# A change to a kernel

A Trainium2 kernel in raw Bass. Each change is traced through the code before it is run; then its result is given, and at the end why.

## The inputs

From the reference program:

~~~python
kernel_name = 'mk_decoder_postln_d4_seqx_r4_60b82e'
~~~

The reference program's inputs, by name, type and shape:

~~~text
x: float32 [8, 100, 256]
ctx_1024: float32 [8, 361, 256]
mask_SxS_bc0: bool [100, 100]
mask_Bx1xSxS2_ik0: int32 [8, 1, 100, 361]
L0_attn_Wq: float32 [256, 256]
L0_attn_Wk: float32 [256, 256]
L0_attn_Wv: float32 [256, 256]
L0_attn_Wo: float32 [256, 256]
L0_xattn_Wq: float32 [256, 256]
L0_xattn_bq: float32 [256]
L0_xattn_Wk: float32 [256, 256]
L0_xattn_bk: float32 [256]
L0_xattn_Wv: float32 [256, 256]
L0_xattn_bv: float32 [256]
L0_xattn_Wp: float32 [256, 256]
L0_xattn_bp: float32 [256]
L0_ffn_weight: float32 [256, 256]
L0_ffn_ln_gamma: float32 [256]
L0_ffn_ln_beta: float32 [256]
L1_attn_w_in: float32 [1024, 256]
L1_attn_w_conv: float32 [512, 1, 4]
L1_attn_w_xproj: float32 [96, 512]
L1_attn_w_dt: float32 [512, 64]
L1_attn_b_dt: float32 [512]
L1_attn_A_log: float32 [512, 16]
L1_attn_D: float32 [512]
L1_attn_w_out: float32 [256, 512]
L1_xattn_Wq: float32 [256, 1024]
L1_xattn_bq: float32 [1024]
L1_xattn_Wk: float32 [256, 1024]
L1_xattn_bk: float32 [1024]
L1_xattn_Wv: float32 [256, 1024]
L1_xattn_bv: float32 [1024]
L1_xattn_Wo: float32 [1024, 256]
L1_xattn_bo: float32 [256]
L1_ffn_wq: float32 [256, 256]
L1_ffn_wk: float32 [256, 256]
L1_ffn_wv: float32 [256, 256]
L1_ffn_wp: float32 [256, 256]
L1_ffn_wo: float32 [256, 256]
L1_ffn_ln1_g: float32 [256]
L1_ffn_ln1_b: float32 [256]
L1_ffn_ln2_g: float32 [256]
L1_ffn_ln2_b: float32 [256]
L1_ffn_sel_w: float32 [256, 32]
L1_ffn_keys: float32 [32, 256, 128]
L1_ffn_values: float32 [32, 128, 256]
L2_attn_norm_w: float32 [256]
L2_attn_Wq: float32 [256, 256]
L2_attn_Wk: float32 [256, 256]
L2_attn_Wv: float32 [256, 256]
L2_attn_Wbeta: float32 [8, 256]
L2_attn_bbeta: float32 [8]
L2_attn_Wig: float32 [8, 256]
L2_attn_big: float32 [8]
L2_attn_Wog: float32 [8, 256]
L2_attn_bog: float32 [8]
L2_attn_Wout: float32 [256, 256]
L2_attn_bout: float32 [256]
L2_xattn_Wq: float32 [256, 256]
L2_xattn_Wk: float32 [256, 256]
L2_xattn_Wv: float32 [256, 256]
L2_xattn_hist_W: float32 [256, 512]
L2_xattn_hist_b: float32 [512]
L2_xattn_hist_ln_g: float32 [512]
L2_xattn_hist_ln_b: float32 [512]
L2_xattn_ctx_W1: float32 [512, 128]
L2_xattn_ctx_b1: float32 [128]
L2_xattn_ctx_W2: float32 [128, 1]
L2_xattn_ctx_b2: float32 [1]
L2_xattn_kg_W1: float32 [512, 256]
L2_xattn_kg_b1: float32 [256]
L2_xattn_kg_ln_g: float32 [256]
L2_xattn_kg_ln_b: float32 [256]
L2_xattn_kg_W2: float32 [256, 144]
L2_xattn_kg_b2: float32 [144]
L2_xattn_proj_W: float32 [256, 256]
L2_xattn_proj_b: float32 [256]
L2_ffn_gate_w: float32 [15, 256]
L2_ffn_fc1_w: float32 [15, 512, 256]
L2_ffn_fc1_b: float32 [15, 512]
L2_ffn_geglu_mult: float32 [15, 256]
L2_ffn_fc2_w: float32 [15, 256, 256]
L2_ffn_fc2_b: float32 [15, 256]
L2_ffn_s_fc1_w: float32 [1024, 256]
L2_ffn_s_fc1_b: float32 [1024]
L2_ffn_s_geglu_mult: float32 [512]
L2_ffn_s_fc2_w: float32 [256, 512]
L2_ffn_s_fc2_b: float32 [256]
L3_attn_wqk: float32 [256, 256]
L3_attn_wov: float32 [256, 256]
L3_xattn_W_q: float32 [256, 256]
L3_xattn_W_k: float32 [256, 256]
L3_xattn_W_v: float32 [256, 256]
L3_xattn_W_o: float32 [256, 256]
L3_ffn_g_shared: float32 [256]
L3_ffn_W1_s: float32 [2, 256, 1024]
L3_ffn_b1_s: float32 [2, 1024]
L3_ffn_W2_s: float32 [2, 1024, 256]
L3_ffn_b2_s: float32 [2, 256]
L3_ffn_g_routed: float32 [256]
L3_ffn_W1_r: float32 [8, 256, 1024]
L3_ffn_b1_r: float32 [8, 1024]
L3_ffn_W2_r: float32 [8, 1024, 256]
L3_ffn_b2_r: float32 [8, 256]
L3_ffn_centroids: float32 [256, 8]
~~~

## The kernel

This version passes the check below. Parts that the changes do not touch are left out, as marked.

~~~python
from collections import namedtuple
from contextlib import ExitStack, contextmanager
import numpy as np
import concourse.bass as bass
import concourse.mybir as mybir
F32 = mybir.dt.float32
F32R = mybir.dt.float32r
I32 = mybir.dt.int32
U8 = mybir.dt.uint8
ALU = mybir.AluOpType
ACT = mybir.ActivationFunctionType
AX = mybir.AxisListType
B, S, D = 8, 100, 256
KEYS = 361
# ... lines 15 to 17 left out
KROWS = 121
# ... lines 19 to 21 left out
TURN = 4
# ... lines 23 to 38 left out
def norm_sum_vector(dve, st, s, y, x_b, bias, j=0):
# ... lines 40 to 47 left out
def norm_stats_vector(dve, st, s, j=0):
# ... lines 49 to 51 left out
def normalise_vector(dve, st, s, j=0, gain=None, shift=None):
# ... lines 53 to 63 left out
def rstd_pool(pool, st, s, j=0, eps=1e-5):
# ... lines 65 to 68 left out
def store_pool(pool, st, s, x_b, j=0):
    pool.wait_ge(s.xnew_ready, j + 1)
    pool.tensor_copy(x_b, st.xnew[:, j, :]).then_inc(s.x_stored, 1)
def turn_tensor(pe, st, s, bank, j=0):
# ... lines 73 to 76 left out
def store_scalar(act, st, s, bank, xt_b, j=0):
    act.wait_ge(s.xnew_turned, j + 1)
    act.activation(xt_b, st.ps[:, bank, 0:KT * S].rearrange("p (k t) -> p k t", k=KT), ACT.Copy)
def attention(nc, st, name, heads, hd, cross, w, bias=None, plus_one=False, mask=None, mask_dram=None,
              rope=None, xT=None, inner=None, bd=None, conv=None):
# ... lines 82 to 96 left out
    masked = mask is not None or mask_dram is not None or bd is not None or conv is not None
# ... lines 98 to 127 left out
    with ExitStack() as ctx:
        def sb(n, shape, dt=F32):
            return ctx.enter_context(nc.sbuf_tensor(f"{name}_{n}", shape, dt))
# ... lines 131 to 142 left out
        bd_cur = sb("bd_cur", [S, 2, heads, S]) if bd is not None else None
# ... lines 144 to 151 left out
        with stage_sems(nc, ["buffers_cleared"]) as s, nc.Block() as block:
# ... lines 153 to 162 left out
        with nc.Fori(0, B // TURN) as turn, stage_sems(nc, sems + NORM_SEMS) as s, nc.Block() as block:
            batch = lambda j: turn * TURN + j
            side_copied = [s.side_copied0, s.side_copied1]
            def wait_copied(eng, items):
                for bank in (0, 1):
                    n = max([place[x] // 2 + 1 for x in items if place[x] % 2 == bank], default=0)
                    if n:
                        eng.wait_ge(side_copied[bank], n)
# ... lines 171 to 184 left out
            def _(sp):
                for j in range(TURN):
                    if mask_dram is not None:
                        if j >= 2:
                            sp.wait_ge(s.mask_ready, j - 1)
                        sp.dma_start(mask_i[:, j % 2, :], mask_dram[batch(j)]).then_inc(s.mask_loaded, 16)
                        sp.wait_ge(s.mask_loaded, 16 * (j + 1))
                    if bd is not None:
                        if j >= 2:
                            sp.wait_ge(s.masked_ready, (j - 1) * groups)
                        sp.dma_start(bd_cur[:, j % 2], bd(batch(j))).then_inc(s.bd_loaded, 16)
                        sp.wait_ge(s.bd_loaded, 16 * (j + 1))
# ... lines 197 to 261 left out
            def _(pe):
                def issue(x):
# ... lines 264 to 280 left out
                    elif kind == "v":
                        t, col = part
                        rows = min(krows, nk - t * krows)
                        src = ctx_cur if cross else xcur
                        for k in range(KT):
                            last = pe.matmul(st.ps[0:rows, bank, 0:vw], src[:, j, k, t * krows:t * krows + rows], w.v[:, k, col:col + vw],
# ... lines 287 to 371 left out
            def _(act):
                def copy_out(x):
# ... lines 374 to 389 left out
                    elif kind == "v":
                        t, col = part
                        rows = min(krows, nk - t * krows)
                        step = act.activation(vals[0:rows, j % nv, t, col:col + vw], st.ps[0:rows, bank, 0:vw], ACT.Copy)
# ... lines 394 to 428 left out
            def _(dve):
                def copy_out(x):
# ... lines 431 to 440 left out
                    elif kind == "v":
                        t, col = part
                        rows = min(krows, nk - t * krows)
                        dve.tensor_tensor(vals[0:rows, j % nv, t, col:col + vw], st.ps[0:rows, bank, 0:vw], bias["v"][0:rows, col:col + vw],
# ... lines 445 to 473 left out
                def maxima(n):
# ... lines 475 to 479 left out
                    rows = score_tile(n)
                    if masked:
                        if n >= 2:
                            dve.wait_ge(s.exp_done, (n - 1) * pg)
                        if bd is not None:
# ... lines 485 to 494 left out
                        dve.tensor_tensor(s_sb[:, n % 2], rows, m, ALU.add).then_inc(s.masked_ready, 1)
                        dve.wait_ge(s.masked_ready, n + 1)
                        rows = s_sb[:, n % 2]
                    dve.tensor_reduce(nmax[:, j, g * pg:(g + 1) * pg], rows, AX.X, ALU.max, negate=True).then_inc(s.max_ready, 1)
# ... lines 499 to 536 left out
def l0_ffn(nc, st, dram):
    QB, EPS, LN_EPS = 128.0, 1e-5, 1e-3
    ROUND = 12582912.0
    wt = st.w["f2w"]
    with ExitStack() as ctx:
        def sb(n, shape, dt=F32):
            return ctx.enter_context(nc.sbuf_tensor(f"l0f_{n}", shape, dt))
# ... lines 544 to 550 left out
        with stage_sems(nc, ["ones_set", "wabs_ready", "wsum_ready", "beta_step", "stats_done", "mv_done",
                             "vareps_done", "rstd_done", "norm_done", "affine_done", "absmax_ready", "gmax_ready",
                             "g_step", "xq_done", "wq_step"]) as s, nc.Block() as block:
# ... lines 554 to 606 left out
        with nc.Fori(0, B // TURN) as turn, stage_sems(nc, ["cur_ready", "cur_turned", "curT_ready"] + NORM_SEMS) as s, nc.Block() as block:
# ... lines 608 to 647 left out
def l1_attn(nc, st, dram):
    DIN, NS, R, TAPS = 512, 16, 64, 4
# ... lines 650 to 658 left out
    with ExitStack() as ctx:
        def sb(n, shape, dt=F32):
            return ctx.enter_context(nc.sbuf_tensor(f"l1a_{n}", shape, dt))
# ... lines 662 to 665 left out
        with ExitStack() as ctx2:
            def sb2(n, shape, dt=F32):
                return ctx2.enter_context(nc.sbuf_tensor(f"l1a_{n}", shape, dt))
# ... lines 669 to 671 left out
            with stage_sems(nc, ["hpad_zero", "proj_ready", "hs_raw", "gate_done", "conv_step", "hs_done", "xdbl_ready",
                                 "xdbl_done", "dt_ready", "v_done", "abs_done", "exp_done", "log_done", "sp_step",
                                 "delta_done", "a_done", "a_negative"]) as s, nc.Block() as block:
# ... lines 675 to 764 left out
        with ExitStack() as ctx2:
            def sb2(n, shape):
                return ctx2.enter_context(nc.sbuf_tensor(f"l1a_{n}", shape, F32))
# ... lines 768 to 773 left out
            with nc.Fori(0, 2) as j, stage_sems(nc, ["bc_ready", "bc_copied", "dx_ready", "da_ready", "da_reset", "dbx_ready", "scan_done",
                                                     "zc_ready", "sum_done", "skip_done", "tile_done"]) as s, nc.Block() as block:
# ... lines 776 to 849 left out
        with nc.Fori(0, B // TURN) as turn, stage_sems(nc, ["cur_ready"] + NORM_SEMS) as s, nc.Block() as block:
# ... lines 851 to 880 left out
class Gate:
    def __init__(self, nc, ctx, name, experts, top, ones_in_front, ones_behind, turns_per_gate=1):
        def sb(n, shape):
            return ctx.enter_context(nc.sbuf_tensor(f"{name}_{n}", shape, F32))
# ... lines 885 to 928 left out
def experts(nc, st, name, kind, units, unit_cols, dram_w, gate, gate_row, inputs, b2):
# ... lines 930 to 937 left out
    with ExitStack() as ctx:
        def sb(n, shape, dt=F32):
            return ctx.enter_context(nc.sbuf_tensor(f"{name}_{n}", shape, dt))
# ... lines 941 to 952 left out
        with stage_sems(nc, sems) as s, nc.Block() as block:
# ... lines 954 to 966 left out
            def run(eng, body):
                body(0, 0)
                for lo, hi in zip(cuts[:-1], cuts[1:]):
                    which = [n for n, (u, _) in enumerate(inputs) if u // 2 <= lo][-1]
                    with eng.Fori(lo, hi) as i:
# ... lines 972 to 978 left out
            def after(eng, sem, value, least=1):
                if type(value) is not int or value >= least:
                    eng.wait_ge(sem, value)
# ... lines 982 to 987 left out
            def _(sp):
                def body(i, _):
                    for sl in sorted({sl for _, sl, _ in tiles_of(i)}):
                        u = i * 2 + sl
                        after(sp, s.w_split, 2 * u - 2)
                        sp.dma_start(landing[sl][:], dram_w[u]).then_inc(weights_loaded[sl], 16)
                        if type(i) is int and i == 0 and sl == 0:
                            for r in range(gate.repeats):
                                sp.dma_start(gate.dram[:, r, :], gate.gateT[:].rearrange("e b t -> e (b t)")).then_inc(s.gates_stored, 16)
                            sp.wait_ge(s.gates_stored, 16 * gate.repeats)
                        after(sp, s.y_done, 2 * u - 2)
                        sp.dma_start(gates[sl][:], gate_rows[gate_row(i, sl)].partition_broadcast(P)).then_inc(gates_loaded[sl], 16)
                run(sp, body)
# ... lines 1001 to 1116 left out
def experts_tail(nc, st):
    with nc.Fori(0, B // TURN) as turn, stage_sems(nc, ["cur_ready"] + NORM_SEMS) as s, nc.Block() as block:
# ... lines 1119 to 1146 left out
def l2_ffn(nc, st, dram):
    E, TOP, EPS = 15, 3, 1e-20
    with ExitStack() as ctx:
        sb = lambda n, shape: ctx.enter_context(nc.sbuf_tensor(f"l2f_{n}", shape, F32))
        st.yT, st.ycur = sb("yT", [P, KT, TOK]), sb("ycur", [P, TURN, KT, S])
        raw, expsum, rexpsum = sb("raw", [S, B, E]), sb("expsum", [S, B]), sb("rexpsum", [S, B])
        gate = Gate(nc, ctx, "l2f", E, TOP, 0, 2)
        with stage_sems(nc, GATE_SEMS + ["marks_set", "exp_done"]) as s, nc.Block() as block:
# ... lines 1155 to 1192 left out
def l3_ffn(nc, st, dram):
    E, TOP, EPS = 8, 2, float(np.finfo(np.float32).eps)
    with ExitStack() as ctx:
        sb = lambda n, shape: ctx.enter_context(nc.sbuf_tensor(f"l3f_{n}", shape, F32))
        st.yT, st.ycur = sb("yT", [P, KT, TOK]), sb("ycur", [P, TURN, KT, S])
        xs, xr = sb("xs", [P, KT, B, S]), sb("xr", [P, KT, B, S])
        ss, ms = sb("ss", [S, TURN]), sb("ms", [S, TURN])
        gate = Gate(nc, ctx, "l3f", E, TOP, 2, 0, turns_per_gate=2)
        with stage_sems(nc, GATE_SEMS + ["marks_set"]) as s, nc.Block() as block:
            @block.gpsimd
            def _(pool):
                gate.pool_marks(pool, s)
            @block.tensor
            def _(pe):
                gate.tensor_logits(pe, st, s, st.XT, st.w["f11gate"].rearrange("p (k e) -> p k e", k=KT))
                gate.tensor_turn(pe, st, s)
            @block.scalar
            def _(act):
                act.wait_ge(s.logits_ready, 1)
                act.wait_ge(s.marks_set, 1)
                act.activation(gate.scores[:, :, 0:E], gate.logits(st), ACT.Sigmoid).then_inc(s.score_ready, 1)
                gate.scalar_store(act, st, s)
            @block.vector
            def _(dve):
                out, scores, left = gate.vector_pick(dve, s)
                dve.tensor_reduce(gate.total[:], scores, AX.X, ALU.add).then_inc(s.gate_step, 1)
                dve.wait_ge(s.gate_step, 1)
                dve.reciprocal(gate.rtotal[:], gate.total[:]).then_inc(s.gate_step, 1)
                dve.tensor_tensor(out, scores, left, ALU.subtract).then_inc(s.gate_step, 1)
                dve.wait_ge(s.gate_step, 3)
                dve.tensor_tensor(out, out, gate.wide(gate.rtotal), ALU.mult).then_inc(s.gate_ready, 1)
        with nc.Fori(0, B // TURN) as turn, stage_sems(nc, ["sq_ready", "ms_ready", "rms_ready", "xn_ready", "xn_turned", "xs_done",
                                                            "twice_done"]) as s, nc.Block() as block:
            @block.gpsimd
            def _(pool):
                for j in range(TURN):
                    pool.wait_ge(s.sq_ready, j + 1)
                    pool.tensor_scalar(ms[:, j:j + 1], ss[:, j:j + 1], 1.0 / D, EPS, ALU.mult, ALU.add).then_inc(s.ms_ready, 1)
                    pool.wait_ge(s.ms_ready, j + 1)
                    pool.tensor_tensor(st.rstd[:, j:j + 1], ms[:, j:j + 1], st.minus_half[0:S, :], ALU.pow).then_inc(s.rms_ready, 1)
            @block.tensor
            def _(pe):
                for j in range(TURN):
                    pe.wait_ge(s.xn_ready, j + 1)
                    for k in range(KT):
                        last = pe.transpose(st.ps[:, j, k * S:(k + 1) * S], st.xnew[:, j, k * P:(k + 1) * P], st.ident[0:S, 0:S])
                    last.then_inc(s.xn_turned, 1)
            @block.scalar
            def _(act):
                for j in range(TURN):
                    act.wait_ge(s.xn_turned, j + 1)
                    for k in range(KT):
                        ps = st.ps[:, j, k * S:(k + 1) * S]
                        act.activation(xs[:, k, turn * TURN + j, :], ps, ACT.Copy, scale=st.w["f11gs"][:, k:k + 1]).then_inc(s.xs_done, 1)
                        act.activation(xr[:, k, turn * TURN + j, :], ps, ACT.Copy, scale=st.w["f11gr"][:, k:k + 1]).then_inc(s.xs_done, 1)
            @block.vector
            def _(dve):
                for j in range(TURN):
                    x_b = st.X[:, turn * TURN + j, :]
                    dve.scalar_tensor_tensor(st.resid[:, j, :], x_b, 1.0, x_b, ALU.mult, ALU.mult, accum_out=ss[:, j:j + 1]).then_inc(s.sq_ready, 1)
                for j in range(TURN):
                    x_b = st.X[:, turn * TURN + j, :]
                    dve.wait_ge(s.rms_ready, j + 1)
                    dve.tensor_scalar(st.xnew[:, j, :], x_b, st.rstd[:, j:j + 1], None, ALU.mult).then_inc(s.xn_ready, 1)
                    dve.wait_ge(s.xn_ready, j + 1)
                    dve.tensor_tensor(x_b, x_b, x_b, ALU.add).then_inc(s.twice_done, 1)
        flat = lambda t: t[:].rearrange("p k b t -> p k (b t)")
        experts(nc, st, "l3f", "gelu", 40, KT * 2 * P + 2 * D + 2, dram["l3_ffn_units"], gate,
                lambda i, sl: i, [(0, flat(xs)), (8, flat(xr))], st.w["f11b2"])
        experts_tail(nc, st)
def l1_ffn(nc, st, dram):
    E, TOP, H = 32, 4, 16
    REL = 2 * S - 1
    ROW, PITCH = 200, 3300
    scratch = nc.dram_tensor("l1f_positions", (B, S * PITCH), F32).ap()
    wq = st.w["f5q"].rearrange("p (k n) -> p k n", k=KT)
    wp = st.w["f5p"].rearrange("p (k n) -> p k n", k=KT)
    pe_table = st.w["f5pe"].rearrange("p (k n) -> p k n", k=KT)
    with ExitStack() as ctx:
        sb = lambda n, shape: ctx.enter_context(nc.sbuf_tensor(f"l1f_{n}", shape, F32))
        st.yT, st.ycur = sb("yT", [P, KT, TOK]), sb("ycur", [P, TURN, KT, S])
        x2T = sb("x2T", [P, KT, B, S])
        with ExitStack() as ctx2:
            sb2 = lambda n, shape: ctx2.enter_context(nc.sbuf_tensor(f"l1f_{n}", shape, F32))
            x1T = sb2("x1T", [P, KT, B, S])
            with ExitStack() as ctx3:
                sb3 = lambda n, shape: ctx3.enter_context(nc.sbuf_tensor(f"l1f_{n}", shape, F32))
# ... lines 1280 to 1286 stand in the diff
                        for m in range(KT):
                            for k in range(KT):
                                last = pe.matmul(st.ps[:, m, 0:REL], wp[:, k, m * P:(m + 1) * P], pe_table[:, k, :], start=(k == 0), stop=(k == KT - 1))
                        last.then_inc(s.p_ready, 1)
                    @block.scalar
                    def _(act):
                        act.wait_ge(s.p_ready, 1)
                        act.activation(pT[:], st.ps[:, 0:KT, 0:REL], ACT.Copy).then_inc(s.p_done, 1)
                with nc.Fori(0, B // TURN) as turn, stage_sems(nc, NORM_SEMS + ["x1_stored", "q_ready", "q_copied", "q_spread", "bd_ready", "bd_copied0",
                                                                               "bd_copied1", "bd_stored"]) as s, nc.Block() as block:
                    pairs = H // 2
# ... lines 1298 to 1306 stand in the diff
                            eng.activation(out, ps, ACT.Copy).then_inc(s.bd_copied1, 1)
                    @block.gpsimd
                    def _(pool):
                        for j in range(TURN):
                            pool.tensor_copy(st.resid[:, j, :], st.X[:, turn * TURN + j, :]).then_inc(s.resid_ready, 1)
                        for j in range(TURN):
                            rstd_pool(pool, st, s, j)
                        for j in range(TURN):
                            pool.wait_ge(s.q_copied, j + 1)
                            if j >= 2:
                                pool.wait_ge(s.bd_ready, (j - 1) * pairs)
                            for m in range(KT):
                                pool.tensor_tensor(q_pad[:, j % 2, 8 * m:8 * m + 8, :], q1[:, j, m, :].unsqueeze(1).to_broadcast([P, 8, S]),
                                                   st.head_mask[16].unsqueeze(2).to_broadcast([P, 8, S]), ALU.mult).then_inc(s.q_spread, 1)
                    @block.vector
                    def _(dve):
                        for j in range(TURN):
                            dve.wait_ge(s.resid_ready, j + 1)
                            norm_stats_vector(dve, st, s, j)
                        for j in range(TURN):
                            normalise_vector(dve, st, s, j, st.w["f5g1"][0:S, :], st.w["f5s1"][0:S, :])
                        for n in range(0, TURN * pairs, 2):
                            copy_bd(dve, n)
                    @block.tensor
                    def _(pe):
                        for j in range(TURN):
                            turn_tensor(pe, st, s, 4 + j, j)
                        for j in range(TURN):
                            pe.wait_ge(s.x1_stored, 2 * (j + 1))
                            for m in range(KT):
                                for k in range(KT):
                                    last = pe.matmul(st.ps[:, 4 + j, m * S:(m + 1) * S], wq[:, k, m * P:(m + 1) * P], x1_cur[:, j, k, :],
                                                     start=(k == 0), stop=(k == KT - 1))
                            last.then_inc(s.q_ready, 1)
                        for n in range(TURN * pairs):
                            j, g = divmod(n, pairs)
                            if g == 0:
                                pe.wait_ge(s.q_spread, (j + 1) * KT)
                            if n >= 4:
                                pe.wait_ge(s.bd_copied0 if n % 2 == 0 else s.bd_copied1, n // 2 - 1)
                            for i in range(2):
                                h = 2 * g + i
                                last = pe.matmul(st.ps[0:S, n % 4, i * REL:(i + 1) * REL], q_pad[:, j % 2, h, :], pT[:, h // 8, :], start=True, stop=True)
                            last.then_inc(s.bd_ready, 1)
                    @block.scalar
                    def _(act):
                        for j in range(TURN):
                            act.wait_ge(s.xnew_turned, j + 1)
                            ps = st.ps[:, 4 + j, 0:KT * S].rearrange("p (k t) -> p k t", k=KT)
                            act.activation(x1_cur[:, j], ps, ACT.Copy).then_inc(s.x1_stored, 1)
                            act.activation(x1T[:, :, turn * TURN + j, :], ps, ACT.Copy).then_inc(s.x1_stored, 1)
                        for j in range(TURN):
                            act.wait_ge(s.q_ready, j + 1)
                            act.activation(q1[:, j], st.ps[:, 4 + j, 0:KT * S].rearrange("p (m t) -> p m t", m=KT), ACT.Copy, scale=0.25).then_inc(s.q_copied, 1)
                        for n in range(1, TURN * pairs, 2):
                            copy_bd(act, n)
                    @block.sync
                    def _(sp):
                        for j in range(TURN):
# ... lines 1366 to 1373 stand in the diff
            w = weights(st, "f5")
            attention(nc, st, "l1f", H, 16, False, w, xT=x1T, inner=InnerNorm(st.w["f5g2"][0:S, :], st.w["f5s2"][0:S, :], x2T), bd=skewed)
        gate = Gate(nc, ctx, "l1f", E, TOP, 0, 0)
        with stage_sems(nc, GATE_SEMS + ["marks_set"]) as s, nc.Block() as block:
            @block.gpsimd
            def _(pool):
                gate.pool_marks(pool, s)
            @block.tensor
            def _(pe):
                gate.tensor_logits(pe, st, s, x2T, st.w["f5sel"].rearrange("p (k e) -> p k e", k=KT))
                gate.tensor_turn(pe, st, s)
            @block.scalar
            def _(act):
                act.wait_ge(s.logits_ready, 1)
                act.wait_ge(s.marks_set, 1)
                act.activation(gate.scores[:, :, 0:E], gate.logits(st), ACT.Sigmoid).then_inc(s.score_ready, 1)
                gate.scalar_store(act, st, s)
            @block.vector
            def _(dve):
                out, scores, left = gate.vector_pick(dve, s)
                dve.tensor_tensor(out, scores, left, ALU.subtract).then_inc(s.gate_ready, 1)
        experts(nc, st, "l1f", "relu", E // 2, KT * 2 * P + 2 * D, dram["l1_ffn_units"], gate,
                lambda i, sl: i * 2 + sl, [(0, x2T[:].rearrange("p k b t -> p k (b t)"))], None)
        experts_tail(nc, st)
def l2_attn(nc, st, dram):
    H, HD, EPS = 8, 32, 1e-6
    HPT = P // HD
    view = lambda n: st.w[n].rearrange("p (k n) -> p k n", k=KT)
    wq, wk, wrq, wrk = view("a6q"), view("a6k"), view("a6rq"), view("a6rk")
    wvg, wout = view("a6vg"), view("a6o")
    VG = D + 3 * H
    norm_w, gate_bias = st.w["a6norm"][0:S, :], st.w["a6bgates"][0:S, :]
    cos, sin, head_mask = st.w["a6cos"], st.w["a6sin"], st.w["a6heads"]
    js = range(TURN)
    with ExitStack() as ctx:
        def sb(n, shape):
            return ctx.enter_context(nc.sbuf_tensor(f"l2a_{n}", shape, F32))
        ss, ms = sb("ss", [S, TURN]), sb("ms", [S, TURN])
        hT = sb("hT", [P, TURN, KT, S])
        qk, rqk = sb("qk", [P, TURN, 2 * KT, S]), sb("rqk", [P, TURN, 2 * KT, S])
        q_pad = sb("q_pad", [P, TURN, H, S])
        vg = sb("vg", [S, TURN, VG])
        beta_pad = sb("beta_pad", [P, TURN, S])
        entries, decay = sb("entries", [S, TURN, H, S]), sb("decay", [S, TURN, H, S])
        o_sb, oT = sb("o_sb", [S, TURN, D]), sb("oT", [P, TURN, KT, S])
        with stage_sems(nc, ["first_zero"]) as s, nc.Block() as block:
            @block.gpsimd
            def _(pool):
                pool.memset(beta_pad[:], 0.0).then_inc(s.first_zero, 1)
        sems = ["sq_ready", "ms_ready", "rms_ready", "h_ready", "h_turned", "hT_ready", "vg_ready", "qk_ready", "rqk_ready",
                "vg_done", "gates_done", "qk_done", "rope_step", "rotated", "q_spread", "beta_turned", "beta_done", "f_ready",
                "entries_ready", "decay_ready", "scores_ready", "weighed_ready", "heads_done", "o_ready", "o_turned", "oT_ready"]
        with nc.Fori(0, B // TURN) as turn, stage_sems(nc, sems + NORM_SEMS) as s, nc.Block() as block:
            x_b = lambda j: st.X[:, turn * TURN + j, :]
            tiles = lambda bank, n: st.ps[:, bank, 0:n * S].rearrange("p (m t) -> p m t", m=n)
            wide = lambda t, n: t.unsqueeze(1).to_broadcast([P, n, S])
            @block.gpsimd
            def _(pool):
                for j in js:
                    pool.wait_ge(s.sq_ready, j + 1)
                    pool.tensor_scalar(ms[:, j:j + 1], ss[:, j:j + 1], 1.0 / D, EPS, ALU.mult, ALU.add).then_inc(s.ms_ready, 1)
                    pool.wait_ge(s.ms_ready, j + 1)
                    pool.tensor_tensor(st.vareps[:, j:j + 1], ms[:, j:j + 1], st.minus_half[0:S, :], ALU.pow).then_inc(s.rms_ready, 1)
                for j in js:
                    pool.wait_ge(s.gates_done, j + 1)
                    pool.tensor_tensor(entries[:, j], st.ident[0:S, 0:S].unsqueeze(1).to_broadcast([S, H, S]),
                                       vg[:, j, D:D + H].unsqueeze(2).to_broadcast([S, H, S]), ALU.mult).then_inc(s.entries_ready, 1)
                    pool.wait_ge(s.rotated, j + 1)
                    for m in range(KT):
                        pool.tensor_tensor(q_pad[:, j, m * HPT:(m + 1) * HPT, :], wide(qk[:, j, m, :], HPT),
                                           head_mask.unsqueeze(2).to_broadcast([P, HPT, S]), ALU.mult).then_inc(s.q_spread, 1)
                for j in js:
                    rstd_pool(pool, st, s, j)
                for j in js:
                    store_pool(pool, st, s, x_b(j), j)
            @block.tensor
            def _(pe):
                for j in js:
                    pe.wait_ge(s.h_ready, j + 1)
                    for k in range(KT):
# ... lines 1454 to 1474 left out
                for j in js:
                    pe.wait_ge(s.gates_done, j + 1)
                    pe.wait_ge(s.qk_done, j + 1)
                    pe.transpose(st.ps[0:H, 2 * j + 1, 0:S], vg[:, j, D + 2 * H:VG], st.ident[0:S, 0:S]).then_inc(s.beta_turned, 1)
                for j in js:
                    pe.wait_ge(s.beta_done, j + 1)
                    pe.wait_ge(s.rotated, j + 1)
                    for h in range(H):
# ... lines 1483 to 1485 left out
                for j in js:
                    pe.wait_ge(s.decay_ready, 2 * (j + 1))
                    pe.wait_ge(s.q_spread, KT * (j + 1))
                    for h in range(H):
# ... lines 1490 to 1492 left out
                for j in js:
                    pe.wait_ge(s.weighed_ready, 2 * (j + 1))
                    for h in range(H):
# ... lines 1496 to 1510 left out
            def _(act):
# ... lines 1512 to 1519 left out
                for j in js:
                    act.wait_ge(s.beta_turned, j + 1)
                    act.activation(beta_pad[0:H, j, 1:S], st.ps[0:H, 2 * j + 1, 1:S], ACT.Copy).then_inc(s.beta_done, 1)
# ... lines 1523 to 1528 left out
            def _(dve):
# ... lines 1530 to 1558 left out
                for j in js:
                    dve.wait_ge(s.heads_done, j + 1)
                    dve.tensor_tensor(o_sb[:, j, :].rearrange("q (h d) -> q h d", d=HD), st.ps[0:S, 2 * j, 0:D].rearrange("q (h d) -> q h d", d=HD),
                                      vg[:, j, D + H:D + 2 * H].unsqueeze(2).to_broadcast([S, H, HD]), ALU.mult).then_inc(s.o_ready, 1)
# ... lines 1563 to 1566 left out
def l2_xattn(nc, st, dram):
    H, C, TAPS, NT, EPS = 16, 512, 9, 3, 1e-5
    CT, W2 = C // P, H * TAPS
# ... lines 1570 to 1573 left out
    rows = [min(KROWS, KEYS - t * KROWS) for t in range(NT)]
    with ExitStack() as ctx:
# ... lines 1576 to 1578 left out
        with ExitStack() as ctx2:
# ... lines 1580 to 1589 left out
            with stage_sems(nc, ["buffers_set", "hist_rows_loaded"]) as s, nc.Block() as block:
                @block.sync
                def _(sp):
                    sp.dma_start(hist_rows[:], dram["hist_rows"]).then_inc(s.hist_rows_loaded, 16)
                    sp.wait_ge(s.hist_rows_loaded, 16)
# ... lines 1595 to 1607 left out
            with nc.Fori(0, B // TURN) as turn, stage_sems(nc, sems) as s, nc.Block() as block:
                bank = lambda j, i: 2 * j + i % 2
                part = lambda j, t: eh[0:rows[t], j, t, :]
# ... lines 1611 to 1621 left out
                def _(pe):
                    for n, (j, t) in enumerate(tiles):
# ... lines 1624 to 1627 left out
                        for k in range(KT):
                            last = pe.matmul(st.ps[0:rows[t], bank(j, t), 0:C], ctx_cur[:, j, k, t * KROWS:t * KROWS + rows[t]], w_hist[:, k, :],
                                             start=(k == 0), stop=(k == KT - 1))
                        last.then_inc(s.eh_ready, 1)
                    for i, pair in enumerate(pairs):
                        pe.wait_ge(s.eh_done, PAIR * NT * (i + 1))
                        for c in range(CT):
                            for j in pair:
                                if c >= 2:
                                    pe.wait_ge(s.ehT_done, turns.index((c - 2, j)) + 1)
                                for t in range(NT):
                                    last = pe.transpose(st.ps[:, bank(j, c), t * KROWS:t * KROWS + rows[t]], part(j, t)[:, c * P:(c + 1) * P],
                                                        st.ident[0:rows[t], 0:rows[t]])
# ... lines 1641 to 1649 left out
                    for j in js:
                        pe.wait_ge(s.p_row, j + 1)
                        for t in range(NT):
                            last = pe.matmul(st.ps[0:rows[t], bank(j, 0), t:t + 1], aw[0:1, j, t * KROWS:t * KROWS + rows[t]], st.ident[0:1, 0:1], start=True, stop=True)
                        last.then_inc(s.p_turned, 1)
                    for j in js:
                        pe.wait_ge(s.p_col, NT * (j + 1))
                        for t in range(NT):
                            last = pe.matmul(st.ps[0:TURN, bank(0, 1), 0:C], pcol[0:rows[t], j, t, :], part(j, t),
# ... lines 1659 to 1686 left out
                def _(dve):
                    for i, (pair, t) in enumerate(steps):
                        for n, j in enumerate(pair, i * PAIR):
                            dve.wait_ge(s.eh_ready, n + 1)
                            dve.tensor_tensor(part(j, t), st.ps[0:rows[t], bank(j, t), 0:C], hb[0:rows[t], :], ALU.add).then_inc(s.eh_biased, 1)
                            dve.wait_ge(s.eh_biased, n + 1)
                            dve.bn_stats(hstats[0:rows[t], t, j, :], part(j, t)).then_inc(s.stats_done, 1)
                            dve.wait_ge(s.stats_done, n + 1)
                            dve.bn_aggr(hmv[0:rows[t], t, j, :], hstats[0:rows[t], t, j, :]).then_inc(s.mv_done, 1)
                        for n, j in enumerate(pair, i * PAIR):
                            dve.wait_ge(s.mv_done, n + 1)
                            dve.scalar_tensor_tensor(part(j, t), part(j, t), hmv[0:rows[t], t, j, 0:1], hg[0:rows[t], :], ALU.subtract, ALU.mult).then_inc(s.eh_step, 1)
                        dve.wait_ge(s.hrstd_done, i + 1)
                        for n, j in enumerate(pair, i * PAIR):
                            dve.wait_ge(s.eh_step, n + 1)
                            dve.scalar_tensor_tensor(part(j, t), part(j, t), hrstd[0:rows[t], t, j:j + 1], hs[0:rows[t], :], ALU.mult, ALU.add).then_inc(s.eh_normed, 1)
# ... lines 1703 to 1712 left out
                    for j in js:
                        dve.wait_ge(s.p_turned, j + 1)
                        for t in range(NT):
                            dve.tensor_copy(pcol[0:rows[t], j, t, j:j + 1], st.ps[0:rows[t], bank(j, 0), t:t + 1]).then_inc(s.p_col, 1)
            kp, kpT, kern8 = sb2("kp", [B, D]), sb2("kpT", [P, KT, B]), sb2("kern8", [B, H, TAPS])
            kstats, kmv, kvar, krstd = sb2("kstats", [B, 6]), sb2("kmv", [B, 2]), sb2("kvar", [B, 1]), sb2("krstd", [B, 1])
            kmax, ksum = sb2("kmax", [B, H]), sb2("ksum", [B, H])
# ... lines 1720 to 1725 left out
            with stage_sems(nc, sems) as s, nc.Block() as block:
                @block.sync
                def _(sp):
                    sp.dma_start(net_rows[:], dram["kernel_net_rows"]).then_inc(s.rows_loaded, 16)
                    sp.dma_start(m_u8[:], dram["self_mask"]).then_inc(s.mask_loaded, 16)
# ... lines 1731 to 1765 left out
                def _(dve):
# ... lines 1767 to 1783 left out
                    dve.tensor_tensor(kern8[:], kern8[:], kmax[:].unsqueeze(2).to_broadcast([B, H, TAPS]), ALU.subtract).then_inc(s.kern_step, 1)
# ... lines 1785 to 1789 left out
                    dve.tensor_tensor(kern8[:], kern8[:], kmax[:].unsqueeze(2).to_broadcast([B, H, TAPS]), ALU.mult).then_inc(s.kern8_done, 1)
# ... lines 1791 to 1796 left out
        attention(nc, st, "l2x_a", H, 16, False, weights(st, "a7"), bias={"o": st.w["a7bo"]}, conv=conv)
# ... lines 1798 to 1832 left out
def rows_on_partitions(*parts):
    rows = np.concatenate(parts)
    return np.concatenate([rows, np.zeros((P - len(rows), rows.shape[1]), rows.dtype)])
# ... lines 1836 to 1922 left out
def program(nc, dram, out, stages):
    plan = pack_plan()
    st = State()
    with ExitStack() as ctx:
        def sb(n, shape, dt=F32):
            return ctx.enter_context(nc.sbuf_tensor(n, shape, dt))
        st.X = sb("X", [S, B, D])
        st.XT = sb("XT", [P, KT, B, S])
        st.ctxT = sb("ctxT", [P, B, KT, KEYS])
        st.ps = ctx.enter_context(nc.psum_tensor("ps", [P, 8, BANK], F32))
        st.resid, st.xnew = sb("resid", [S, TURN, D]), sb("xnew", [S, TURN, D])
        st.stats, st.meanvar = sb("stats", [S, TURN, 6]), sb("meanvar", [S, TURN, 2])
        st.vareps, st.rstd = sb("vareps", [S, TURN]), sb("rstd", [S, TURN])
        st.minus_half = sb("minus_half", [P, 1])
        st.tables = sb("tables_sb", [P, sum(n for _, n in TABLES)])
        ends = np.cumsum([n for _, n in TABLES])
        st.ident, st.causal, st.shift, heads16, heads64 = (st.tables[:, int(end) - n:int(end)] for (_, n), end in zip(TABLES, ends))
        st.head_mask = {16: heads16, 64: heads64}
        st.w = {}
# ... lines 1942 to 1954 left out
        with nc.Block() as block:
            @block.sync
            def _(sp):
                sp.dma_start(st.X[:], dram["x_tokens"]).then_inc(start_loaded, 16)
                sp.dma_start(st.XT[:], dram["x_features"]).then_inc(start_loaded, 16)
                sp.dma_start(st.tables[:], dram["tables"]).then_inc(start_loaded, 16)
                sp.dma_start(packs[stages[0]], dram[f"pack{stages[0]}"]).then_inc(pack_loaded[stages[0]], 16)
                sp.dma_start(st.ctxT[:], dram["ctx_features"]).then_inc(start_loaded, 16)
                sp.wait_ge(start_loaded, 64)
# ... lines 1964 to 1966 left out
        for n, i in enumerate(stages):
            with nc.Block() as block:
                @block.sync
                def _(sp, n=n, i=i):
                    if n + 1 < len(stages):
                        nxt = stages[n + 1]
                        sp.dma_start(packs[nxt], dram[f"pack{nxt}"]).then_inc(pack_loaded[nxt], 16)
                    sp.wait_ge(pack_loaded[i], 16)
            STAGES[i](nc, st, dram)
        with nc.Block() as block:
            @block.sync
            def _(sp):
                sp.dma_start(out.rearrange("b t d -> t b d"), st.X[:]).then_inc(x_out, 16)
                sp.wait_ge(x_out, 16)
# ... lines 1981 to 1995 left out
def scaled_query_bias(nc, st, prefix, scale):
    bq = st.w[prefix + "bq"]
    with stage_sems(nc, ["bias_scaled"]) as s, nc.Block() as block:
# ... lines 1999 to 2016 left out
~~~

## The check

Each version is built for the chip and then run in the instruction-level simulator with its race detector on. The run must end, and the outputs must be finite and agree with the reference within bounds. A version can fail by a data race, a semaphore race, a deadlock, NaN or inf, wrong values, a read of memory that it has not written, or a refusal by the build. The simulator fills memory that was never written with NaN and refuses most reads of bytes that still belong to an earlier tile.

## Change 1, to the kernel above

~~~diff
--- before.py
+++ after.py
@@ -1280,7 +1280,7 @@
                 pT = sb3("pT", [P, KT, REL])
                 q1, x1_cur = sb3("q1", [P, TURN, KT, S]), sb3("x1_cur", [P, TURN, KT, S])
                 q_pad = sb3("q_between", [P, 2, H, S])
-                bd = sb3("bd", [S, H, REL])
+                bd = sb3("bd", [S, 2, H, REL])
                 with stage_sems(nc, ["p_ready", "p_done"]) as s, nc.Block() as block:
                     @block.tensor
                     def _(pe):
@@ -1298,9 +1298,9 @@
                     def copy_bd(eng, n):
                         j, g = divmod(n, pairs)
                         eng.wait_ge(s.bd_ready, n + 1)
-                        if j >= 1:
-                            eng.wait_ge(s.bd_stored, 16 * j)
-                        out, ps = bd[:, 2 * g:2 * g + 2, :], st.ps[0:S, n % 4, 0:2 * REL].rearrange("p (h r) -> p h r", h=2)
+                        if j >= 2:
+                            eng.wait_ge(s.bd_stored, 16 * (j - 1))
+                        out, ps = bd[:, j % 2, 2 * g:2 * g + 2, :], st.ps[0:S, n % 4, 0:2 * REL].rearrange("p (h r) -> p h r", h=2)
                         if n % 2 == 0:
                             eng.tensor_copy(out, ps).then_inc(s.bd_copied0, 1)
                         else:
@@ -1366,8 +1366,8 @@
                             sp.wait_ge(s.bd_copied0, (j + 1) * pairs // 2)
                             sp.wait_ge(s.bd_copied1, (j + 1) * pairs // 2)
                             rows = scratch[turn * TURN + j, :].rearrange("(i c) -> i c", c=PITCH)[:, 0:H * ROW].rearrange("i (h r) -> i h r", r=ROW)
-                            sp.dma_start(rows[:, :, 0:REL], bd[:]).then_inc(s.bd_stored, 16)
-                            sp.wait_ge(s.bd_stored, 16 * (j + 1))
+                            sp.dma_start(rows[:, :, 0:REL], bd[:, j % 2]).then_inc(s.bd_stored, 16)
+                        sp.wait_ge(s.bd_stored, 16 * TURN)
             def skewed(b):
                 rows = scratch[b, S - 1:S - 1 + S * (PITCH - 1)].rearrange("(i c) -> i c", c=PITCH - 1)
                 return rows[:, 0:H * ROW].rearrange("i (h r) -> i h r", r=ROW)[:, :, 0:S]
~~~

### Trace

1. The hunks in order.
   - Hunk 1: `bd` grows from `[S, H, REL]` to `[S, 2, H, REL]`, in SBUF, F32.
   - Hunk 2: `copy_bd` waits on `bd_stored` only from `j >= 2`, for `16 * (j - 1)`, and writes slot `j % 2`.
   - Hunk 3: the store reads `bd[:, j % 2]`. The wait after each store becomes one wait for `16 * TURN` (64) after the loop.

2. Shapes. REL = 199, H = 16, S = 100. One slot is 16·199 = 3184 floats, 12736 bytes per partition, so the buffer grows by 12736 bytes. `bd[:, j % 2, 2 * g:2 * g + 2, :]` is [100, 2, 199], and the PSUM view of 398 floats split by h=2 is [100, 2, 199]. `bd[:, j % 2]` is [100, 16, 199], the same as `rows[:, :, 0:REL]`. Partitions come from dim 0 on both sides.

3. Space. Is there room for 12736 more bytes?
   - Visible at this point: X 8·256·4 = 8192, XT 2·800·4 = 6400, ctxT 8·2·361·4 = 23104, resid and xnew 4096 each, giving about 45.9 KB.
   - l1f: yT 6400 (if TOK = 800), ycur 3200, x2T 6400, x1T 6400, pT 1592, q1 and x1_cur 3200 each, q_pad 2·16·100·4 = 12800, and bd now 25472. These total about 68.7 KB.
   - Together about 114.6 KB, plus tables and packs, whose sizes are left out. The Trainium skill gives roughly 208 KiB usable on trn2.
   - `attention` later holds `bd_cur` of 2·16·100·4 = 12800 bytes beside other buffers, after ctx3's buffers, judging by the indentation of `skewed`, have been released. The total cannot be formed, but nothing printed shows an overflow.

4. Slot reuse, in numbers, with pairs = 8. Copies for j = 0 (n = 0..7) write slot 0 and those for j = 1 (n = 8..15) write slot 1, without waiting for a store. Copies for j = 2 (n = 16..23) rewrite slot 0 after `bd_stored >= 16`. Copies for j = 3 (n = 24..31) rewrite slot 1 after `bd_stored >= 32`.

5. Does `bd_stored >= 16` mean that store 0 has finished reading slot 0? Store 0 is issued after `bd_copied0 >= 4` and `bd_copied1 >= 4`. Store 1 is issued after both reach 8. The old `sp.wait_ge(s.bd_stored, 16 * (j + 1))` between them is gone. Copies n = 8..15 need no store to proceed, so both can reach 8 while store 0 is in flight. Then stores 0 and 1 both increment `bd_stored`. The Trainium skill, on DMA semaphores, says each participating engine posts its own +1 and that two DMAs in flight sharing one semaphore can let a wait for 16 pass before the first has landed.

6. Could k make this harmless? The slowest dim is S = 100 on both sides, which by the skill's rule gives k = 10 on HWDGE. The sequencer writes the remaining 6 at once. With both stores issued the semaphore holds 12 and needs 4 completions from any mix of 20. So 16 can be reached while engines of store 0 are still reading slot 0.

7. Does another wait order it? Copy n = 16 waits `bd_ready >= 17`. That matmul waits on `q_spread >= 6` and `bd_copied0 >= 7`. `q_spread` for j = 2 depends on `bd_ready >= 8`. None of these chains contains a store completion. SP itself issues store 1 with no wait on `bd_stored`. The suspicion stays open: the wait for 16 is met by different increments, and the rewrite of slot 0 is ordered after store 0 only by that wait.

8. The wait for 32 at j = 3. Store 2 needs `bd_copied0 >= 12` and `bd_copied1 >= 12`. VectorE waits for 16 at n = 16 and ScalarE at n = 17, so store 2 may be issued with stores 0 and 1 pending. The wait for 32 has the same ambiguity.

9. Deadlock: j = 2 copies need 16, which stores 0 and 1 supply, and those need only earlier copies. No cycle. The final wait for 64 counts all four stores, so it is exact, and scratch is complete before the block ends and `skewed` reads it. The stores write separate rows `turn * TURN + j`, so they do not collide in DRAM.

10. PSUM. Bank n % 4 is still guarded by `bd_copied0/1 >= n // 2 - 1`: n = 4 waits for 1, which is n = 0's copy. Even n stays with VectorE and odd with ScalarE. Banks 4 to 7 hold the q work, so this is untouched.

11. Weighing. Shapes, operands, deadlock and DRAM reads hold. The unclosed item is `eng.wait_ge(s.bd_stored, 16 * (j - 1))` with several stores in flight on one semaphore. Values would probably be right under simulator timing, since store 0 starts well ahead, but a race detector would be expected to object to the intermediate wait. It should report this as a semaphore race, with the data race on slot 0 as its consequence.

Verdict before the run: it fails with a semaphore race (chance of passing: 8 in 100).

### Result

The version failed with a semaphore race.

~~~text
SemaphoreRace: DVE (I-7624) waits for semaphore $170 bd_stored >= 16, which can be met by SP (I-7880) (incremented it to 16) and also by SP (I-7889) (incremented it to 32): on hardware the wait may pass after either.
~~~

## Trying a fix

Step 5 found this: I-7880 and I-7889 match stores 0 and 1, sharing `bd_stored` without a wait between them, and the DVE wait for 16 guards slot 0. Each slot needs its own completion count, which keeps both stores in flight.

~~~diff
--- before.py
+++ after.py
@@ -1294,5 +1294,5 @@
                         act.activation(pT[:], st.ps[:, 0:KT, 0:REL], ACT.Copy).then_inc(s.p_done, 1)
                 with nc.Fori(0, B // TURN) as turn, stage_sems(nc, NORM_SEMS + ["x1_stored", "q_ready", "q_copied", "q_spread", "bd_ready", "bd_copied0",
-                                                                               "bd_copied1", "bd_stored"]) as s, nc.Block() as block:
+                                                                               "bd_copied1", "bd_stored0", "bd_stored1"]) as s, nc.Block() as block:
                     pairs = H // 2
                     def copy_bd(eng, n):
@@ -1300,5 +1300,5 @@
                         eng.wait_ge(s.bd_ready, n + 1)
                         if j >= 2:
-                            eng.wait_ge(s.bd_stored, 16 * (j - 1))
+                            eng.wait_ge(s.bd_stored0 if j % 2 == 0 else s.bd_stored1, 16 * (j // 2))
                         out, ps = bd[:, j % 2, 2 * g:2 * g + 2, :], st.ps[0:S, n % 4, 0:2 * REL].rearrange("p (h r) -> p h r", h=2)
                         if n % 2 == 0:
@@ -1367,6 +1367,7 @@
                             sp.wait_ge(s.bd_copied1, (j + 1) * pairs // 2)
                             rows = scratch[turn * TURN + j, :].rearrange("(i c) -> i c", c=PITCH)[:, 0:H * ROW].rearrange("i (h r) -> i h r", r=ROW)
-                            sp.dma_start(rows[:, :, 0:REL], bd[:, j % 2]).then_inc(s.bd_stored, 16)
-                        sp.wait_ge(s.bd_stored, 16 * TURN)
+                            sp.dma_start(rows[:, :, 0:REL], bd[:, j % 2]).then_inc(s.bd_stored0 if j % 2 == 0 else s.bd_stored1, 16)
+                        sp.wait_ge(s.bd_stored0, 16 * TURN // 2)
+                        sp.wait_ge(s.bd_stored1, 16 * TURN // 2)
             def skewed(b):
                 rows = scratch[b, S - 1:S - 1 + S * (PITCH - 1)].rearrange("(i c) -> i c", c=PITCH - 1)
~~~

Copies for j = 2 and j = 3 wait for 16 on their own slot's semaphore. Store 2 is issued only after all j = 2 copies, hence after their waits, and store 3 likewise after those of j = 3. The final waits for 32 cover all four stores. One more semaphore is needed, and the left-out `stage_sems` likely allocates by name. The buffer size is unchanged, so the remaining risk is a second, hidden fault. Chance of passing: 93 in 100.

The patched version passed the check.

The pass confirms that the per-slot semaphores suffice in the simulator; the patched version was not run on a chip. The patch cures the fault and gives up none of the change: stores to different slots may still overlap, at the price of one more semaphore. The forecast's guess about the left-out `stage_sems` agrees with the run. The hunks were tested only together.

## Why change 1 failed

The deciding rule is on the Trainium skill's DMA page: the engines of a DMA finish independently, so two DMAs in flight on one semaphore can mix their increments, and an intermediate count does not show which of them has landed.

In the first kernel `sp.wait_ge(s.bd_stored, 16 * (j + 1))` kept one store in flight.

By that page a chip could be harmed too: slot 0 may be overwritten while store 0 still reads it, sending wrong rows to `scratch`. Not run.

The trace in hindsight. The verdict before the run was right. Step 5 decided it, by noticing that the removed SP wait lets stores 0 and 1 be in flight together; steps 6 and 7 closed the two ways out.

The message settles the doubt left open in step 7 for the wait for 16. It does not report the wait for 32 in step 8; both waits move to per-slot semaphores in the patched version.

Step 3 could not form a total, because table and pack sizes are left out; the pass of the patched version, with the same buffer, shows that it fits. Step 11's "Values would probably be right under simulator timing" is a guess that no run shows for the failing version.

To carry over. When a wait between two DMAs on one semaphore is dropped, as in doubling a buffer, check every intermediate wait on that semaphore. If a later DMA's increments are ordered neither after that wait nor after the increments that it counts, they can meet it. Restoring such an order or giving each slot its own semaphore cures it; the latter suffices here because a slot's next store is issued only after the waits for its previous one.
